# A change to a kernel

A Trainium2 kernel in Tile for eight cores. Each change is traced through the code before it is run; then its result is given, and at the end why.

## The inputs

From the reference program:

~~~python
kernel_name = 'mk_conv_seq_d1_conv_nhwc256_r4_6969c6'
~~~

The reference program's inputs, by name, type and shape, before any split over the cores:

~~~text
x: bfloat16 [16, 56, 56, 64]
L0_conv_mask_h: bfloat16 [8, 56, 56]
L0_conv_mask_w: bfloat16 [8, 56, 56]
L0_conv_pos_w: bfloat16 [3, 3, 1, 64]
L0_conv_pos_b: bfloat16 [64]
L0_conv_ln1_g: bfloat16 [64]
L0_conv_ln1_b: bfloat16 [64]
L0_conv_q_w: bfloat16 [64, 64]
L0_conv_q_b: bfloat16 [64]
L0_conv_k_w: bfloat16 [64, 64]
L0_conv_k_b: bfloat16 [64]
L0_conv_v_w: bfloat16 [64, 64]
L0_conv_v_b: bfloat16 [64]
L0_conv_lepe_w: bfloat16 [5, 5, 1, 64]
L0_conv_lepe_b: bfloat16 [64]
L0_conv_out_w: bfloat16 [64, 64]
L0_conv_out_b: bfloat16 [64]
L0_conv_ln2_g: bfloat16 [64]
L0_conv_ln2_b: bfloat16 [64]
L0_conv_fc1_w: bfloat16 [64, 256]
L0_conv_fc1_b: bfloat16 [256]
L0_conv_fc2_w: bfloat16 [256, 64]
L0_conv_fc2_b: bfloat16 [64]
~~~

## The kernel

This version passes the check below.

~~~python
from concourse import mybir, bass
from concourse.libnrt import PhysicalAddress, get_dma_mask_from_physical, logical_to_physical_core_id
from concourse.kernels.custom_comms.operand import DstId, remote_transfer
AF = mybir.ActivationFunctionType
ALU = mybir.AluOpType
AX = mybir.AxisListType
BF = mybir.dt.bfloat16
F32 = mybir.dt.float32
H = 56
NH = 8
CH = 8
NCH = 7
TOK = CH * H
EPS = 1e-6
SCALE = 8 ** -0.5
RANKS = 8
def to_rank0(node_id_4, logical):
    phys = lambda lg: logical_to_physical_core_id(lg, node_id_4, trn_type="TRN2")
    me = logical % RANKS
    dst = phys(logical - me)
    masks = [get_dma_mask_from_physical(phys(logical - me + r), dst) for r in range(RANKS)]
    return me, dst, masks[me], sum(bin(m).count("1") for m in masks)
def input_shard_spec():
    return {"x": (("core_a", "core_b", "hbm"), None, None, None)}
def kernel(tc, ins, outs):
    nc = tc.nc
    g = lambda n: ins["L0_conv_" + n][tuple(slice(None) for _ in ins["L0_conv_" + n].shape)]
    out = outs[0]
    mm = nc.tensor.matmul
    V = nc.vector
    S = nc.scalar
    P_ = nc.gpsimd
    E_ = mybir.EngineType
    with (
        tc.sbuf_pool(name="cst", bufs=1) as cst,
        tc.sbuf_pool(name="big", bufs=1) as big,
        tc.sbuf_pool(name="wk", bufs=2) as wk,
        tc.sbuf_pool(name="pp", bufs=4) as ppool,
    ):
        lgcm = tc.psum_pool(name="lg", bufs=2)
        lgp = lgcm.__enter__()
        apcm = tc.psum_pool(name="ap", bufs=4)
        msp = apcm.__enter__()
        mansched = tc.manual_schedule(engines={E_.PE, E_.Activation, E_.DVE})
        mansched.__enter__()
        xt = big.tile([112, 56, 64], BF, name="xt")
        xsrc = ins["x"][:, :, :, :].rearrange("b h w c -> (b h) w c")
        nc.sync.dma_start(out=xt[:, 0:28, :], in_=xsrc[:, 0:28, :])
        nc.sync.dma_start(out=xt[:, 28:56, :], in_=xsrc[:, 28:56, :])
        vrow = {}
        def ld(tile_, base, names, eng):
            r = 0
            for n in names:
                src = g(n)
                if n in ("pos_w", "lepe_w"):
                    src, cnt = src.rearrange("a b o c -> (a b o) c"), (9 if n == "pos_w" else 25)
                elif n == "fc1_b":
                    src, cnt = src.rearrange("(m f) -> m f", m=4), 4
                else:
                    src, cnt = src[None, :], 1
                eng.dma_start(out=tile_[r:r + cnt, 0, :], in_=src)
                vrow[n] = base + r
                r += cnt
        rows0 = cst.tile([10, 2, 64], BF, name="rows0")
        rows1 = cst.tile([5, 2, 64], BF, name="rows1")
        rows2 = cst.tile([34, 2, 64], BF, name="rows2")
        w64 = cst.tile([64, 3, 64], BF, name="w64")
        w64l = cst.tile([64, 5, 64], BF, name="w64l")
        mq = cst.tile([128, 8, 56], BF, name="mq")
        w2s = cst.tile([128, 2, 64], BF, name="w2s")
        ld(rows0, 0, ["pos_w", "pos_b"], S)
        S.preload_act_table_set("natural_log_exp_and_others")
        ld(rows1, 10, ["ln1_g", "ln1_b", "q_b", "k_b", "v_b"], S)
        ident = cst.tile([128, 128], BF, name="ident")
        V.memset(ident[:], 1.0)
        P_.affine_select(out=ident[:], in_=ident[:], compare_op=ALU.is_equal, fill=0.0, base=0,
                         pattern=[[-1, 128]], channel_multiplier=1)
        V.memset(mq[32:64], 0.0)
        V.memset(mq[96:128], 0.0)
        nc.sync.dma_start(out=mq[0:56], in_=g("mask_w").rearrange("n q k -> q n k"))
        nc.sync.dma_start(out=mq[64:120], in_=g("mask_h").rearrange("n q k -> q n k"))
        for i, n in enumerate(["q_w", "k_w", "v_w"]):
            nc.sync.dma_start(out=w64[:, i, :], in_=g(n)[:, :])
        ld(rows2, 15, ["lepe_w", "lepe_b", "out_b", "ln2_g", "ln2_b", "fc1_b", "fc2_b"], nc.sync)
        nc.sync.dma_start(out=w64l[:, 0, :], in_=g("out_w")[:, :])
        nc.sync.dma_start(out=w64l[:, 1:5, :], in_=g("fc1_w").rearrange("c (m f) -> c m f", m=4))
        nc.sync.dma_start(out=w2s[:], in_=g("fc2_w").rearrange("(m f) c -> f m c", m=2))
        hm = cst.tile([128, 4], F32, name="hm")
        P_.memset(hm[:], 1.0)
        for k in range(4):
            hv = hm[32 * k:32 * k + 32, :]
            P_.affine_select(out=hv, in_=hv, compare_op=ALU.is_ge, fill=0.0, base=0,
                             pattern=[[-8, 4]], channel_multiplier=1)
            P_.affine_select(out=hv, in_=hv, compare_op=ALU.is_ge, fill=0.0, base=7,
                             pattern=[[8, 4]], channel_multiplier=-1)
        attcm = tc.sbuf_pool(name="att", bufs=1)
        att = attcm.__enter__()
        kt = att.tile([128, 64, 64], BF, name="kt")
        qe = att.tile([128, 4, 56, 56], BF, name="qe")
        eq = cst.tile([128, 8, 2, 64], BF, name="eq")
        dwl = cst.tile([128, 2, 3, 3, 128], BF, name="dwl")
        obd = cst.tile([128, 128], BF, name="obd")
        wo4 = cst.tile([128, 4, 2, 64], BF, name="wo4")
        f1 = cst.tile([128, 2, 128], BF, name="f1")
        xp = [big.tile([128, 58, 30], BF, name=f"xp{i}") for i in range(2)]
        vp = big.tile([128, 2, 2, 30, 30], BF, name="vp")
        vs = [att.tile([128, CH, 272], BF, name=f"vs{i}") for i in range(NCH)]
        for sl in (vp[:, :, :, 0:1, :], vp[:, :, :, 29:30, :], vp[:, :, :, 1:29, 0:1], vp[:, :, :, 1:29, 29:30]):
            P_.memset(sl, 0.0)
        P_.memset(kt[:, 0:56, 56:64], 0.0)
        P_.memset(kt[:, 56:64, :], 0.0)
        P_.memset(eq[:, :, :, 56:64], 0.0)
        P_.memset(vs[0][:].rearrange("p a b -> p (a b)").bitcast(F32), 0.0)
        P_.memset(dwl[:].rearrange("p a b c d -> p (a b c d)").bitcast(F32), 0.0)
        for t in vs[1:]:
            P_.memset(t[:].rearrange("p a b -> p (a b)").bitcast(F32), 0.0)
        P_.memset(obd[:], 0.0)
        P_.memset(wo4[:], 0.0)
        warm = msp.tile([128, 4, 128], F32, name="warm", tag="ms")
        def warmup(n):
            for k in range(n):
                mm(warm[:, k % 4], lhsT=ident[:], rhs=ident[:], start=True, stop=True)
        vec = cst.tile([128, 49], F32, name="vec")
        vecb = cst.tile([128, 49], BF, name="vecb")
        vc = lambda n, k=0: vec[:, vrow[n] + k:vrow[n] + k + 1]
        vcb = lambda n, k=0: vecb[:, vrow[n] + k:vrow[n] + k + 1]
        def vecprep(tile_, n, base, dup=True):
            if dup:
                V.tensor_copy(tile_[:, 1, :], tile_[:, 0, :])
            pv = msp.tile([128, 48], F32, name="pv", tag="ms")
            mm(pv[:, 0:n], lhsT=tile_[:], rhs=ident[0:n, 0:n], start=True, stop=True)
            V.tensor_copy(vec[:, base:base + n], pv[:, 0:n])
            V.tensor_copy(vecb[:, base:base + n], pv[:, 0:n])
        for t in xp:
            for sl in (t[:, 0:1, :], t[:, 57:58, :], t[:, 1:57, 0:1], t[:, 1:57, 29:30]):
                V.memset(sl, 0.0)
        dwp = cst.tile([128, 2, 2, 3, 64], BF, name="dwp")
        V.memset(dwp[:].rearrange("p a b c d -> p (a b c d)").bitcast(F32), 0.0)
        avg = cst.tile([128, 128], BF, name="avg")
        V.memset(avg[:], 0.0)
        V.memset(avg[0:64, 0:64], 1.0 / 64)
        V.memset(avg[64:128, 64:128], 1.0 / 64)
        od = cst.tile([128, 2, 2, 2, 8], BF, name="od")
        V.memset(od[:], 0.0)
        for n2 in range(2):
            V.memset(od[0:64, n2, 0, n2, :], 1.0)
            V.memset(od[64:128, n2, 1, n2, :], 1.0)
        eps_t = cst.tile([128, 1], F32, name="eps_t")
        V.memset(eps_t[:], EPS)
        qbd = cst.tile([128, 128], BF, name="qbd")
        kbd = cst.tile([128, 128], BF, name="kbd")
        rid = cst.tile([128, 2, 64], BF, name="rid")
        for t in (qbd, kbd, rid):
            V.memset(t[:], 0.0)
        iid = cst.tile([128, 64], BF, name="iid")
        V.tensor_tensor(iid[:], ident[:, 0:64], ident[:, 64:128], ALU.add)
        for p in range(2):
            V.tensor_copy(rid[64 * p:64 * p + 64, p, :], iid[64 * p:64 * p + 64, :])
        cen = cst.tile([128, 128], BF, name="cen")
        V.tensor_tensor(cen[:], ident[:], avg[:], ALU.subtract)
        id2 = cst.tile([64, 2, 64], BF, name="id2")
        V.tensor_copy(id2[:, 0, :], ident[0:64, 0:64])
        V.tensor_copy(id2[:, 1, :], ident[0:64, 0:64])
        identp = cst.tile([128, 4, 2, 16], BF, name="identp")
        V.tensor_copy(identp[:], ident[:].rearrange("p (i j r) -> p j i r", i=2, j=4))
        def diag(eng, dst, a, K, dx, base):
            hs = slice(64 * a, 64 * a + 64)
            src = vecb[hs, base:base + K * K].rearrange("p (y x) -> p y x", y=K)[:, :, dx:dx + 1]
            eng.tensor_tensor(dst, iid[hs].unsqueeze(1).to_broadcast([64, K, 64]),
                              src.to_broadcast([64, K, 64]), ALU.mult)
        def xpose(q):
            ps = msp.tile([128, 4, 2, 56], F32, name="ms", tag="ms")
            for k in range(4):
                w2 = 4 * q + k
                mm(ps[:, k], lhsT=xt[:, 2 * w2:2 * w2 + 2, :], rhs=ident[0:112, 0:112], start=True, stop=True)
            for i in range(2):
                o_ = xp[i][:, 1:57, 1 + 4 * q:5 + 4 * q].rearrange("p h w -> p w h")
                if i == 0 and q < 3:
                    V.tensor_copy(o_, ps[:, :, i, :])
                else:
                    S.copy(o_, ps[:, :, i, :])
        warmup(20)
        for q in range(3):
            xpose(q)
        vecprep(rows0, 10, 0)
        for q in range(3, 7):
            xpose(q)
        for p in range(2):
            for dx in range(3):
                wpos = p + dx - 1
                pair, a = wpos // 2, wpos % 2
                s = pair + 1 if p == 0 else pair
                diag(V, dwp[64 * a:64 * a + 64, p, s], a, 3, dx, vrow["pos_w"])
        wraw = cst.tile([128, 8, 64], BF, name="wraw")
        wgt = cst.tile([128, 7, 64], BF, name="wgt")
        vg = cst.tile([128, 64], BF, name="vg")
        fb = cst.tile([128, 8], F32, name="fb")
        fbv = cst.tile([128, 2], F32, name="fbv")
        def dense1():
            vecprep(rows1, 5, 10)
            pw = msp.tile([128, 192], F32, name="pw", tag="ms")
            mm(pw[:], lhsT=id2[:], rhs=w64[:], start=True, stop=True)
            V.tensor_copy(wraw[:, 0:3, :], pw[:].rearrange("p (a b) -> p a b", a=3))
            V.tensor_scalar(wgt[:, 0:3, :], wraw[:, 0:3, :], vc("ln1_g"), None, ALU.mult)
        def dense2():
            pwc = msp.tile([128, 3, 64], F32, name="pwc", tag="ms")
            mm(pwc[:], lhsT=cen[:], rhs=wgt[:, 0:3, :], start=True, stop=True)
            pb = msp.tile([128, 8], F32, name="pb", tag="ms")
            for i in range(2):
                hs = slice(64 * i, 64 * i + 64)
                for k in range(3):
                    mm(pb[hs, k:k + 1], lhsT=wraw[hs, k, :], rhs=vcb("ln1_b")[hs], start=True, stop=True)
            for i in range(2):
                hs = slice(64 * i, 64 * i + 64)
                V.tensor_copy(qbd[hs, hs], pwc[hs, 0, :])
                V.tensor_scalar(kbd[hs, hs], pwc[hs, 1, :], SCALE, None, ALU.mult)
            V.tensor_copy(vg[:], pwc[:, 2, :])
            V.tensor_tensor(fb[:, 0:3], pb[:, 0:3], vec[:, vrow["q_b"]:vrow["q_b"] + 3], ALU.add)
            V.tensor_scalar(fb[:, 1:2], fb[:, 1:2], SCALE, None, ALU.mult)
        def dense3():
            wr = cst.tile([64, 2, 4, 32], BF, name="wr")
            rr1 = cst.tile([5, 2, 4, 32], BF, name="rr1")
            for t_, s_ in ((wr, wraw[0:64, 2, :]), (rr1, rows1[:, 0, :])):
                k = t_.shape[0]
                V.tensor_copy(t_[:], s_.rearrange("p (b c) -> p b c", b=2).unsqueeze(2).to_broadcast([k, 2, 4, 32]))
            pb = msp.tile([128, 2], F32, name="pb2", tag="ms")
            for b in range(2):
                o_ = pb[:, b:b + 1]
                mm(o_, lhsT=wr[:, b].rearrange("p q c -> p (q c)"), rhs=vcb("ln1_b")[0:64], start=True, stop=False)
                mm(o_, lhsT=rr1[:, b].rearrange("p q c -> p (q c)"), rhs=ident[0:5, 4:5], start=False, stop=True)
            V.tensor_copy(fbv[:], pb[:])
        mmax = cst.tile([128, 8], F32, name="mmax")
        msub = cst.tile([128, 8, 56], F32, name="msub")
        et = [cst.tile([128, 8, 56], BF, name=f"et{ax}") for ax in range(2)]
        def mask1():
            V.tensor_reduce(mmax[:], mq[:], axis=AX.X, op=ALU.max)
            V.tensor_tensor(msub[:], mq[:], mmax[:].unsqueeze(2).to_broadcast([128, 8, 56]), ALU.subtract)
            S.activation(eq[:, :, 0, 0:56], msub[:], AF.Exp)
            P_.tensor_copy(eq[:, :, 1, 0:56], eq[:, :, 0, 0:56])
        def mask2(ax):
            pe_ = msp.tile([128, 8, 56], F32, name="pe", tag="ms")
            hs = slice(64 * ax, 64 * ax + 56)
            for n in range(8):
                mm(pe_[:, n], lhsT=eq[hs, n], rhs=ident[hs, hs], start=True, stop=True)
            V.tensor_copy(et[ax][:], pe_[:])
        dense1()
        kvb = cst.tile([128, 1], BF, name="kvb")
        ob = cst.tile([128, 1], F32, name="ob")
        operm = cst.tile([128, 128], BF, name="operm")
        vl = cst.tile([128, 2, 26], F32, name="vl")
        vlb = cst.tile([128, 2, 26], BF, name="vlb")
        rl = cst.tile([26, 2, 4, 32], BF, name="rl")
        def rowdup():
            V.tensor_copy(rows2[:, 1, :], rows2[:, 0, :])
            V.tensor_copy(rl[:], rows2[0:26, 0, :].rearrange("p (b c) -> p b c", b=2).unsqueeze(2).to_broadcast([26, 2, 4, 32]))
        def late0():
            vecprep(rows2, 34, 15, dup=False)
            pv = msp.tile([128, 2, 26], F32, name="pv", tag="ms")
            for b in range(2):
                mm(pv[:, b], lhsT=rl[:, b].rearrange("p q c -> p (q c)"), rhs=ident[0:26, 0:26], start=True, stop=True)
            V.tensor_copy(vl[:], pv[:])
            V.tensor_copy(vlb[:], pv[:])
            P_.tensor_copy(id4[:], ident[0:64, 0:64].rearrange("p (b c) -> p b c", b=2).unsqueeze(2).to_broadcast([64, 2, 4, 32]))
            iq = cst.tile([128, 32], BF, name="iq")
            P_.tensor_tensor(iq[:], iid[:, 0:32], iid[:, 32:64], ALU.add)
            span = lambda d: (slice(0, 3), 0, 3) if d == 0 else (slice(0, 2), 1, 2) if d == 1 else (slice(1, 3), 1, 2)
            for b in range(2):
                for sub in range(16):
                    sy, sx, py, px = sub >> 3, sub >> 2 & 1, sub >> 1 & 1, sub & 1
                    q, o = 2 * sy + sx, 2 * py + px
                    (ys, k0, ny), (xs, j0, nx) = span(sy - py), span(sx - px)
                    hs = slice(32 * q, 32 * q + 32)
                    src = vlb[hs, b, 0:25].rearrange("p (y x) -> p y x", y=5)[:, k0::2, j0::2]
                    shp = [32, ny, nx, 32]
                    P_.tensor_tensor(dwl[hs, b, ys, xs, 32 * o:32 * o + 32],
                                     iq[hs].unsqueeze(1).unsqueeze(1).to_broadcast(shp),
                                     src.unsqueeze(3).to_broadcast(shp), ALU.mult)
        def late1():
            pw = ptp.tile([128, 320], F32, name="pw", tag="pt")
            mm(pw[:], lhsT=id2[:], rhs=w64l[:], start=True, stop=True)
            V.tensor_copy(wraw[:, 3:8, :], pw[:].rearrange("p (a b) -> p a b", a=5))
            V.tensor_scalar(wgt[:, 3:7, :], wraw[:, 4:8, :], vc("ln2_g"), None, ALU.mult)
        def late2():
            pwc = ptp.tile([128, 4, 64], F32, name="pwc", tag="pt")
            mm(pwc[:], lhsT=cen[:], rhs=wgt[:, 3:7, :], start=True, stop=True)
            V.tensor_copy(f1[:].rearrange("p m f -> p (m f)"), pwc[:].rearrange("p a b -> p (a b)"))
            for i in range(2):
                hs = slice(64 * i, 64 * i + 64)
                V.tensor_copy(obd[hs, hs], wraw[hs, 3, :])
        def late3():
            pb = ptp.tile([128, 2], F32, name="pb", tag="pt")
            for m in range(2):
                mm(pb[:, m:m + 1], lhsT=wraw[0:64, 4 + 2 * m:6 + 2 * m, :].rearrange("p a b -> p (a b)"),
                   rhs=vcb("ln2_b")[0:64], start=True, stop=True)
            r = vrow["fc1_b"]
            for h in range(2):
                hs = slice(64 * h, 64 * h + 64)
                V.tensor_tensor(fb[hs, 3:5], pb[hs, :], vec[hs, r + h:r + h + 3:2], ALU.add)
            V.tensor_copy(kvb[:], fb[:, 2:3])
        def late4():
            po = ptp.tile([128, 132], F32, name="po", tag="pt")
            mm(po[:, 0:1], lhsT=obd[:], rhs=kvb[:], start=True, stop=True)
            mm(po[:, 4:132], lhsT=identp[:], rhs=obd[:], start=True, stop=True)
            V.tensor_tensor(ob[:], po[:, 0:1], vc("out_b"), ALU.add)
            V.tensor_copy(operm[:], po[:, 4:132])
        id4 = cst.tile([64, 2, 4, 32], BF, name="id4")
        def late5():
            pw = ptp.tile([128, 2, 64], F32, name="pw4", tag="pt")
            for b in range(2):
                mm(pw[:, b], lhsT=id4[:, b].rearrange("p q c -> p (q c)"), rhs=w64l[:, 0, :], start=True, stop=True)
            for q in range(4):
                V.tensor_copy(wo4[32 * q:32 * q + 32, q], pw[32 * q:32 * q + 32])
        x1 = big.tile([128, 56, 56], BF, name="x1")
        vw = big.tile([128, 56, 56], BF, name="vw")
        x2 = big.tile([128, 56, 56], BF, name="x2")
        xh2 = big.tile([128, 56, 56], BF, name="xh2")
        st = {}
        def stats_c(src, key, pc=None):
            if pc is None:
                pc = msp.tile([128, TOK], F32, name="pc", tag="ms")[:]
            mm(pc, lhsT=cen[:], rhs=src, start=True, stop=True)
            def square():
                sq = wk.tile([128, TOK], BF, name="sq", bufs=3)
                S.activation(sq[:], pc, AF.Square)
                st["sq", key] = sq
            return square
        def stats_v(key, pvv=None):
            if pvv is None:
                pvv = msp.tile([128, TOK], F32, name="pvv", tag="ms")[:]
            mm(pvv, lhsT=avg[:], rhs=st["sq", key][:], start=True, stop=True)
            def rstd():
                lv = wk.tile([128, TOK], F32, name="lv")
                S.activation(lv[:], pvv, AF.Ln, bias=eps_t[:])
                rs = wk.tile([128, TOK], BF, name="rs", bufs=3)
                S.activation(rs[:], lv[:], AF.Exp, scale=-0.5)
                st["rs", key] = rs
            return rstd
        x1f = lambda c: x1[:, CH * c:CH * c + CH, :].rearrange("p h w -> p (h w)")
        def a_conv(c, p):
            r0 = CH * c
            if p == 0:
                st["px", c] = msp.tile([128, 2, CH, 28], F32, name="px", tag="ms")
            px = st["px", c]
            mats = []
            for s in range(2):
                pair = s - 1 if p == 0 else s
                for dy in range(3):
                    mats.append((dwp[:, p, s, dy, :], dy, pair))
            mats.append((rid[:, p, :], 1, 0))
            for k, (wt, dy, pair) in enumerate(mats):
                for i in range(2):
                    mm(px[64 * i:64 * i + 64, p], lhsT=wt,
                       rhs=xp[i][:, r0 + dy:r0 + dy + CH, 1 + pair:29 + pair],
                       start=(k == 0), stop=(k == len(mats) - 1))
        def a_x1(c):
            x1v = x1[:, CH * c:CH * c + CH, :].rearrange("p h (w a) -> p a h w", a=2)
            V.tensor_scalar(x1v, st["px", c][:], vc("pos_b"), None, ALU.add)
        def a_norm(c):
            xh = wk.tile([128, CH, 56], BF, name="xh")
            V.tensor_tensor(xh[:].rearrange("p h w -> p (h w)"), x1f(c), st["rs", c][:], ALU.mult)
            st["xh", c] = xh
        def a_qk(c):
            r0 = CH * c
            xhf = st["xh", c][:].rearrange("p h w -> p (h w)")
            lg = lgp.tile([128, 2, 512], F32, name="lg")
            pq, pk = lg[:, 0, 0:TOK], lg[:, 1, 0:TOK]
            mm(pq, lhsT=qbd[:], rhs=xhf, start=True, stop=True)
            qb_ = wk.tile([128, CH, 56], BF, name="qb")
            st["qb", c] = qb_
            mm(pk, lhsT=kbd[:], rhs=xhf, start=True, stop=True)
            V.tensor_scalar(qb_[:].rearrange("p h w -> p (h w)"), pq, fb[:, 0:1], None, ALU.add)
            V.tensor_scalar(kt[:, r0:r0 + CH, 0:56], pk.rearrange("p (h w) -> p h w", h=CH), fb[:, 1:2], None, ALU.add)
        def a_qe(c, ns):
            for n in ns:
                V.tensor_scalar(qe[:, n, CH * c:CH * c + CH, :], st["qb", c][:], hm[:, n:n + 1], None, ALU.mult)
        def a_v1(c):
            xh = st["xh", c]
            pv_ = msp.tile([128, CH, 64], F32, name="pv_", tag="ms")
            for rr in range(CH):
                for i in range(2):
                    hs = slice(64 * i, 64 * i + 64)
                    mm(pv_[64 * i:64 * i + 56, rr], lhsT=xh[hs, rr, :], rhs=vg[hs, :], start=True, stop=True)
            st["pv", c] = pv_
        def a_v2(c):
            xh = st["xh", c]
            lg = lgp.tile([128, 2, 512], F32, name="lg")
            pvp = lg[:, :, 0:224].rearrange("p i (b y x) -> p i b y x", b=2, y=4)
            for b in range(2):
                for q in range(4):
                    for i in range(2):
                        hs = slice(64 * i, 64 * i + 64)
                        mm(pvp[32 * q:32 * q + 32, i, b], lhsT=vg[hs, 32 * b:32 * b + 32],
                           rhs=xh[hs].rearrange("p (y a) (x e) -> p a e y x", a=2, e=2)[:, q // 2, q % 2],
                           start=True, stop=True)
            st["pvp", c] = pvp
        def a_vp(c):
            for b in range(2):
                S.activation(vp[:, :, b, 1 + 4 * c:5 + 4 * c, 1:29], st["pvp", c][:, :, b], AF.Identity, bias=fbv[:, b:b + 1])
        def vevac(vst, pv_, copy, imgs=(0, 1)):
            for i in imgs:
                hs = slice(64 * i, 64 * i + 56)
                o_ = vst[hs].rearrange("p r (n x) -> p r n x", n=2)[:, :, :, 0:128]
                o_ = o_.rearrange("p r n (j y) -> p r n j y", j=4)[:, :, :, :, 16 * i:16 * i + 8]
                copy(o_, pv_[hs].rearrange("p r (j n y) -> p r n j y", j=4, n=2))
        def logits(ax, r0, p2, pr):
            lg = lgp.tile([128, 2, 512], F32, name="lg")
            for rr in range(2):
                r = r0 + rr
                for hf in range(2):
                    for im in range(2):
                        ps_ = slice(64 * im + 32 * hf, 64 * im + 32 * hf + 32)
                        if ax == 0:
                            lhsT, rhs = kt[ps_, r, :], qe[ps_, :, r, :]
                        else:
                            lhsT, rhs = kt[ps_, :, r], qe[ps_, :, :, r]
                        mm(lg[64 * im:64 * im + 64, hf, 224 * rr:224 * rr + 224], lhsT=lhsT, rhs=rhs,
                           start=True, stop=True)
            p1 = ppool.tile([128, 2, 448], BF, name="p1", bufs=4)
            S.activation(p1[:], lg[:, :, 0:448], AF.Exp)
            def mult():
                e = et[ax][:].rearrange("p (a n) q -> p a (n q)", a=2).unsqueeze(2).to_broadcast([128, 2, 2, 224])
                V.tensor_tensor(p2[:, :, 2 * pr:2 * pr + 2, :], p1[:].rearrange("p a (r x) -> p a r x", r=2), e, ALU.mult)
            return mult
        def av(p2, vst, row, nd):
            for rr in range(4):
                for n2 in range(2):
                    for j in range(4):
                        x0 = 56 * (2 * (j % 2) + n2)
                        mm(nd[32 * j:32 * j + 32, 0, rr, :],
                           lhsT=vst[:, row + rr, 128 * n2 + 32 * j:128 * n2 + 32 * j + 32],
                           rhs=p2[:, j // 2, rr, x0:x0 + 56], start=(n2 == 0), stop=(n2 == 1))
            for n2 in range(2):
                for j in range(4):
                    x0 = 56 * (2 * (j % 2) + n2)
                    mm(nd[32 * j:32 * j + 32, 1, :, :], lhsT=od[:, n2],
                       rhs=p2[:, j // 2, :, x0:x0 + 56], start=(n2 == 0), stop=(n2 == 1))
        def norm1(nd):
            ls = wk.tile([128, 4, 56], F32, name="ls")
            S.activation(ls[:], nd[:, 1], AF.Ln)
            return ls
        def norm2(nd, ls, dst):
            rr_ = wk.tile([128, 4, 56], F32, name="rr")
            S.activation(rr_[:], ls[:], AF.Exp, scale=-1.0)
            V.tensor_tensor(dst, nd[:, 0], rr_[:], ALU.mult)
        def lepe_steps(pool_, tag, u):
            i, b, hf = u & 1, u >> 1 & 1, u >> 2
            pl = pool_.tile([128, 14, 28], F32, name="pl", tag=tag)
            for k in range(9):
                by, bx = divmod(k, 3)
                mm(pl[:], lhsT=dwl[:, b, by, bx], rhs=vp[:, i, b, by + 14 * hf:by + 14 * hf + 14, bx:bx + 28],
                   start=(k == 0), stop=(k == 8))
                if k == 8:
                    V.tensor_scalar(lep[:, i, b, :, 14 * hf:14 * hf + 14].rearrange("p x y -> p y x"),
                                    pl[:], vl[:, b, 25:26], None, ALU.add)
                yield k
        units = list(range(8))
        def filling():
            while units:
                yield from lepe_steps(plp, "pl", units.pop(0))
                if st.get("hphase"):
                    yield None
        filler = filling()
        def fill(n):
            for _ in range(n):
                if next(filler, None) is None and n < 1000:
                    return
        identv = ident[:].rearrange("p (j i r) -> p i j r", j=4, i=2)
        def h_v(c):
            pt = ptp.tile([128, CH, 64], F32, name="pt", tag="pt")
            for k in range(CH):
                w = CH * c + k
                for i in range(2):
                    mm(pt[64 * i:64 * i + 56, k], lhsT=vw[:, w, :], rhs=identv[:, i], start=True, stop=True)
            st["pt", c] = pt
        ot = big.tile([128, 56, 56], BF, name="ot")
        x2f = lambda c: x2[:, CH * c:CH * c + CH, :].rearrange("p w h -> p (w h)")
        def t1a(c):
            w0 = CH * c
            pool_, tag = (ptp, "pt") if c > 1 and c % 2 else (plp, "pl")
            pp_ = pool_.tile([128, CH, 56], F32, name="pp_", tag=tag)
            mm(pp_[:], lhsT=operm[:], rhs=ot[:, w0:w0 + CH, :], start=True, stop=False)
            ppv = pp_[:].rearrange("p (x e) (y a) -> p a e x y", e=2, a=2)
            for b in range(2):
                for q in range(4):
                    for i in range(2):
                        mm(ppv[64 * i:64 * i + 64, q // 2, q % 2], lhsT=wo4[:, q, b, :],
                           rhs=lep[:, i, b, 4 * c:4 * c + 4, :], start=False, stop=(b == 1 and q == 3))
            V.scalar_tensor_tensor(x2[:, w0:w0 + CH, :], pp_[:], ob[:, 0:1],
                                   x1[:, :, w0:w0 + CH].rearrange("p h w -> p w h"), ALU.add, ALU.add)
        def t1d(c):
            V.tensor_tensor(xh2[:, CH * c:CH * c + CH, :].rearrange("p w h -> p (w h)"), x2f(c), st["rs", ("t", c)][:], ALU.mult)
        lep = big.tile([128, 2, 2, 28, 28], BF, name="lep")
        NG = 2 * NCH
        p2s = {}
        def do_logits(n):
            g, pr = divmod(n, 2)
            ax, m = divmod(g, NG)
            if pr == 0:
                p2s[g] = ppool.tile([128, 2, 4, 224], BF, name="p2", bufs=5)
            return logits(ax, 4 * m + 2 * pr, p2s[g], pr)
        for t in range(NCH):
            c, b, z = t, t - 1, t - 2
            a_conv(c, 0)
            a_conv(c, 1)
            if b >= 0:
                stats_v(b)()
            a_x1(c)
            if z >= 0:
                a_qk(z)
                a_v1(z)
            sq_ = stats_c(x1f(c), c)
            sq_()
            if z >= 0:
                a_v2(z)
                a_vp(z)
            if b >= 0:
                a_norm(b)
            if z >= 0:
                a_qe(z, range(4))
                vevac(vs[z], st["pv", z], S.copy)
            if t == 0:
                dense2()
            if t == 1:
                dense3()
                rowdup()
                mask1()
            if t == 2:
                late0()
            if t in (3, 4):
                mask2(t - 3)
        b, z = NCH - 1, NCH - 2
        first = lepe_steps(msp, "ms", units.pop(0))
        step3 = lambda: [next(first) for _ in range(3)]
        stats_v(b)()
        a_qk(z)
        a_v1(z)
        a_v2(z)
        a_vp(z)
        m0 = do_logits(0)
        a_norm(b)
        a_qe(z, range(4))
        a_qk(b)
        m0()
        a_v1(b)
        vevac(vs[z], st["pv", z], S.copy)
        m1 = do_logits(1)
        a_v2(b)
        a_vp(b)
        step3()
        a_qe(b, (0, 1))
        m1()
        m2 = do_logits(2)
        step3()
        vevac(vs[b], st["pv", b], S.copy)
        a_qe(b, (2, 3))
        m2()
        m3 = do_logits(3)
        step3()
        m3()
        apcm.__exit__(None, None, None)
        ndcm = tc.psum_pool(name="nd", bufs=2, reuse_waits="tile")
        ndp = ndcm.__enter__()
        plcm = tc.psum_pool(name="pl", bufs=1, reuse_waits="tile")
        plp = plcm.__enter__()
        ptcm = tc.psum_pool(name="pt", bufs=1, reuse_waits="tile")
        ptp = ptcm.__enter__()
        nds = {}
        def do_av(g):
            nds[g] = ndp.tile([128, 2, 4, 56], F32, name="nd")
            av(p2s.pop(g), vs[g % NG // 2], 4 * (g % 2), nds[g])
        def do_norm1(g):
            nds[g] = nds[g], norm1(nds[g])
        def do_norm2(g):
            ax, m = divmod(g, NG)
            dst = vw[:, :, 4 * m:4 * m + 4].rearrange("p w h -> p h w") if ax == 0 else ot[:, 4 * m:4 * m + 4, :]
            norm2(*nds.pop(g), dst)
        def t1step(t):
            if t < NCH:
                t1a(t)
            if 0 <= t - 3 < NCH:
                t1d(t - 3)
            if 1 <= t <= NCH + 1:
                lg = lgp.tile([128, 2, 512], F32, name="lg")
                acts = []
                if t - 1 < NCH:
                    acts.append(stats_c(x2f(t - 1), ("t", t - 1), lg[:, 0, 0:TOK]))
                if 0 <= t - 2:
                    acts.append(stats_v(("t", t - 2), lg[:, 1, 0:TOK]))
                for f in acts:
                    f()
            if t >= NCH:
                warm = plp.tile([128, TOK], F32, name="warm2", tag="pl")
                for _ in range(4):
                    mm(warm[:], lhsT=ident[:], rhs=x2f(0), start=True, stop=True)
        sched = {}
        N2 = 4 * NG
        for a in range(2 * NG):
            n0 = 2 * a + 3 if a < NG else min(2 * a + 8, N2 + a - 2 * NG + 4)
            d1, d2 = (1, 2) if n0 < N2 else (1, 1)
            for d, f in ((0, do_av), (d1, do_norm1), (d2, do_norm2)):
                sched.setdefault(n0 + d, []).append((f, a))
        for t in range(NCH + 3):
            sched.setdefault(N2 - 1 if t == 0 else N2 - 1 + t if t < 6 else N2 + t - 1, []).append((t1step, t))
        for c in range(NCH):
            n0 = min(2 * (NG + 2 * c + 2) + 1, N2 - 1)
            sched.setdefault(n0, []).append((h_v, c))
            for i in range(2):
                sched.setdefault(n0 + i, []).append((lambda c, i=i: vevac(vs[c], st["pt", c], V.tensor_copy, (i,)), c))
        for k, f in enumerate((late1, late2, late3, late4, late5)):
            sched.setdefault(4 + 3 * k, []).append((lambda _, f=f: f(), 0))
        for n in range(3, max(sched) + 1):
            if 4 <= n < 4 * NG:
                do_logits(n)()
            if n == N2 - 1:
                fill(1000)
            for f, a in sched.get(n, ()):
                f(a)
            if n == 2 * NG:
                st["hphase"] = True
            if n < 2 * NG and n % 2 == 0:
                fill(3 + n // 2 % 2)
            elif n >= 2 * NG and n % 2 == 1:
                fill(2 + n % 4 // 3)
        ptcm.__exit__(None, None, None)
        plcm.__exit__(None, None, None)
        ndcm.__exit__(None, None, None)
        prcm = tc.psum_pool(name="pr", bufs=2, reuse_waits="tile")
        prp = prcm.__enter__()
        attcm.__exit__(None, None, None)
        latecm = tc.sbuf_pool(name="late", bufs=1, reuse_waits="tile")
        late = latecm.__enter__()
        res = [late.tile([112, 2, 4, 64], BF, name=f"res{c}") for c in range(NCH)]
        ev = [late.tile([112, RANKS, 512], BF, name=f"ev{c}") for c in range(NCH)]
        outv = out[:, :, :, :].rearrange("b h w c -> h b (w c)")
        def fc1(c, m):
            if m == 0:
                st["gl", c] = late.tile([128, 2, 2, TOK], BF, name="gl", bufs=2)
            lg = lgp.tile([128, 2, 512], F32, name="lg")
            for i in range(2):
                hs = slice(64 * i, 64 * i + 64)
                mm(lg[:, i, 0:TOK], lhsT=f1[hs, m, :], rhs=xh2[hs, CH * c:CH * c + CH, :], start=True, stop=True)
            S.activation(st["gl", c][:, m], lg[:, :, 0:TOK], AF.Gelu, bias=fb[:, 3 + m:4 + m])
        def fc2(c):
            gl = st["gl", c]
            pr = prp.tile([128, 4, 2, 56], F32, name="pr")
            perm = lambda ap: ap.rearrange("p (a k) h -> p k a h", a=2)
            for m in range(3):
                for i in range(2):
                    o_ = pr[64 * i:64 * i + 64]
                    if m < 2:
                        mm(o_, lhsT=w2s[:, m, :], rhs=perm(gl[:, m, i, :].rearrange("p (w h) -> p w h", w=CH)),
                           start=(m == 0), stop=False)
                    else:
                        mm(o_, lhsT=ident[:, 64 * i:64 * i + 64], rhs=perm(x2[:, CH * c:CH * c + CH, :]),
                           start=False, stop=True)
            rc = late.tile([128, 4, 2, 56], BF, name="rc", bufs=2)
            V.tensor_scalar(rc[:], pr[:], vc("fc2_b"), None, ALU.add)
            st["rc", c] = rc
        def fin(c):
            rc = st["rc", c]
            pT = prp.tile([128, 4, 128], F32, name="pT")
            for k in range(4):
                mm(pT[0:112, k], lhsT=rc[:, k].rearrange("p a h -> p (a h)"), rhs=ident[:], start=True, stop=True)
            V.tensor_copy(res[c][:].rearrange("p b k c -> p k b c"), pT[0:112].rearrange("p k (b c) -> p k b c", b=2))
        def send(cc, c):
            for arm in tc.SwitchCoreId([E_.Pool, E_.SP], n=256):
                me, dst, mask, total = to_rank0(arm.node_id_4 & 1, arm.logical % 128)
                pa = PhysicalAddress.from_phys(dst)
                cc.remote_dma_fused([remote_transfer(
                    dst_ids=[DstId(rid=arm.pa.rid, pnc=pa.pnc)], dma_engine_mask=mask,
                    remote_sem=cc.sems[c].sem, src=res[c][:].rearrange("p b k c -> p (b k c)"), dst=ev[c][:, me, :])])
                if me == 0:
                    cc.wait_inc(cc.sems[c], total, acquire=[ev[c][:]])
                    for a in range(2):
                        x0 = 64 * (CH * c + 4 * a)
                        nc.sync.dma_start(out=outv[:, :, x0:x0 + 256],
                                          in_=ev[c][56 * a:56 * a + 56].rearrange("p r (b x) -> p (r b) x", b=2))
        with tc.collective(replica_groups=[list(range(RANKS))], shared_outs=[t[:] for t in ev], sems=NCH) as cc:
            for c in range(NCH + 2):
                if c < NCH:
                    fc1(c, 0)
                if 0 <= c - 2:
                    fin(c - 2)
                if c < NCH:
                    fc1(c, 1)
                if 0 <= c - 1 < NCH:
                    fc2(c - 1)
                if c >= 2:
                    send(cc, c - 2)
        mansched.__exit__(None, None, None)
        latecm.__exit__(None, None, None)
        prcm.__exit__(None, None, None)
        lgcm.__exit__(None, None, None)
~~~

## The check

Each version is built for the chip and then run in the instruction-level simulator with its race detector on. The run must end, and the outputs must be finite and agree with the reference within bounds. A version can fail by a data race, a semaphore race, a deadlock, NaN or inf, wrong values, a read of memory that it has not written, or a refusal by the build. The simulator fills memory that was never written with NaN and refuses most reads of bytes that still belong to an earlier tile. Tile gives a tile its slot at its first write; tiles of one tag take their slots in the order in which the code first writes them, while other ready work may be reordered; a deadlock over slots is found when the kernel is built.

## Change 1, to the kernel above

~~~diff
--- before.py
+++ after.py
@@ -476,7 +476,7 @@
         x2f = lambda c: x2[:, CH * c:CH * c + CH, :].rearrange("p w h -> p (w h)")
         def t1a(c):
             w0 = CH * c
-            pool_, tag = (ptp, "pt") if c > 1 and c % 2 else (plp, "pl")
+            pool_, tag = (ptp, "pt") if c > 2 and c % 2 else (plp, "pl")
             pp_ = pool_.tile([128, CH, 56], F32, name="pp_", tag=tag)
             mm(pp_[:], lhsT=operm[:], rhs=ot[:, w0:w0 + CH, :], start=True, stop=False)
             ppv = pp_[:].rearrange("p (x e) (y a) -> p a e x y", e=2, a=2)
@@ -575,20 +575,18 @@
             dst = vw[:, :, 4 * m:4 * m + 4].rearrange("p w h -> p h w") if ax == 0 else ot[:, 4 * m:4 * m + 4, :]
             norm2(*nds.pop(g), dst)
         def t1step(t):
-            if t < NCH:
-                t1a(t)
-            if 0 <= t - 3 < NCH:
-                t1d(t - 3)
-            if 1 <= t <= NCH + 1:
+            if 0 <= t - 2 < NCH:
+                t1d(t - 2)
+            if t <= NCH:
                 lg = lgp.tile([128, 2, 512], F32, name="lg")
                 acts = []
-                if t - 1 < NCH:
-                    acts.append(stats_c(x2f(t - 1), ("t", t - 1), lg[:, 0, 0:TOK]))
-                if 0 <= t - 2:
-                    acts.append(stats_v(("t", t - 2), lg[:, 1, 0:TOK]))
+                if t < NCH:
+                    acts.append(stats_c(x2f(t), ("t", t), lg[:, 0, 0:TOK]))
+                if 0 <= t - 1:
+                    acts.append(stats_v(("t", t - 1), lg[:, 1, 0:TOK]))
                 for f in acts:
                     f()
-            if t >= NCH:
+            if t >= NCH - 1:
                 warm = plp.tile([128, TOK], F32, name="warm2", tag="pl")
                 for _ in range(4):
                     mm(warm[:], lhsT=ident[:], rhs=x2f(0), start=True, stop=True)
@@ -599,8 +597,10 @@
             d1, d2 = (1, 2) if n0 < N2 else (1, 1)
             for d, f in ((0, do_av), (d1, do_norm1), (d2, do_norm2)):
                 sched.setdefault(n0 + d, []).append((f, a))
-        for t in range(NCH + 3):
-            sched.setdefault(N2 - 1 if t == 0 else N2 - 1 + t if t < 6 else N2 + t - 1, []).append((t1step, t))
+        for t in range(NCH + 2):
+            sched.setdefault(N2 + t, []).append((t1step, t))
+        for c, n0 in enumerate((N2 - 3, N2 - 1, N2, N2 + 1, N2 + 2, N2 + 3, N2 + 5)):
+            sched.setdefault(n0, []).append((t1a, c))
         for c in range(NCH):
             n0 = min(2 * (NG + 2 * c + 2) + 1, N2 - 1)
             sched.setdefault(n0, []).append((h_v, c))
@@ -611,16 +611,16 @@
         for n in range(3, max(sched) + 1):
             if 4 <= n < 4 * NG:
                 do_logits(n)()
-            if n == N2 - 1:
+            if n == N2 - 5:
                 fill(1000)
             for f, a in sched.get(n, ()):
                 f(a)
             if n == 2 * NG:
                 st["hphase"] = True
             if n < 2 * NG and n % 2 == 0:
-                fill(3 + n // 2 % 2)
+                fill(3)
             elif n >= 2 * NG and n % 2 == 1:
-                fill(2 + n % 4 // 3)
+                fill(3)
         ptcm.__exit__(None, None, None)
         plcm.__exit__(None, None, None)
         ndcm.__exit__(None, None, None)
~~~

### Trace

1. The diff, in order.
   - `t1a`: the condition moves from `c > 1` to `c > 2`. Only odd `c` uses tag "pt", so the set {3, 5} is the same under both conditions (2 is even).
   - `t1step`: the `t1a` call leaves. `t1d` takes lag 2, `stats_c` lag 0, `stats_v` lag 1. `warm2` (tag "pl") starts at t = 6. Tiles touched: `lg` slots, `sq`, `rs`, `xh2`.
   - Schedule: `t1step(t)` sits at N2+t for t = 0..8, and `t1a(c)` at seven listed steps. Touches `ot`, `lep`, `x2`, "pl", "pt".
   - Main loop: `fill(1000)` moves from N2-1 to N2-5, and both fill counts become 3. Touches the "pl" tiles and `lep`.

2. Constants: NCH = 7, NG = 14, N2 = 56. The `t1a` steps are 53, 55, 56, 57, 58, 59, 61 for c = 0..6; `t1step` runs at 56..64. The old maximum was 56+9-1 = 64 and the new one is 56+8 = 64, so the loop length is unchanged.

3. Is every `ot` row written before `t1a(c)` reads it? It reads `ot[:, w0:w0 + CH, :]`, eight rows, written by `do_norm2` of a = 14+2c and 15+2c (four rows each).
   - For a ≥ 14, n0 = min(2a+8, a+32). a = 15: n0 = 38, norm2 at 40; `t1a(0)` at 53.
   - a = 17: norm2 at 44, against 55. a = 19: norm2 at 48, against 56. a = 21: n0 = 50, norm2 at 52, against 57.
   - a = 23: n0 = 54, norm2 at 56, against `t1a(4)` at 58.
   - a = 24: n0 = 56 with (1, 1), norm2 at 57. a = 25: n0 = 57, norm2 at 58; `t1a(5)` at 59.
   - a = 26: norm2 at 59. a = 27: n0 = 59, norm2 at 60; `t1a(6)` at 61.
   Every write precedes its read in the code, so Tile sees each dependency.

4. Is `lep` complete by step 53? `t1a(0)` reads `lep[:, i, b, 0:4, :]` for both i, both b and the full last axis, so all eight units are needed. Unit 0 is finished by the three `step3()` calls. Seven remain, 63 matmul yields.
   - Even n = 4..26 gives 12 steps of 3, 36 yields, exactly four units.
   - `hphase` is set at n = 28. At 29 the generator resumes, meets `yield None`, and `fill(3)` returns. Steps 31, 33, 35 do a unit; 37 returns on None; 39, 41, 43 do a unit; 45 returns on None; 47 and 49 do six of nine.
   - At 51, `fill(1000)` runs before the step's scheduled functions. Because `n < 1000` is false it does not stop on None, so the last three matmuls and the `tensor_scalar` into `lep` are issued. Later calls of `fill(3)` find the generator empty.
   All of `lep` is written two steps before the first reader.

5. Can the single "pl" slot block? Its tiles in order: the lepe units (last evacuated at 51), `pp_` of c = 0 (53), 1 (55), 2 (56), 4 (58), 6 (61), then `warm2` at 62, 63, 64. Each `pp_` is written by PE and read by the `scalar_tensor_tensor` issued right after it, so its release does not depend on a later instruction. `warm2` has no reader and is released after its matmuls. No tile of the tag is open when the next is first written; a cycle cannot form.

6. And the single "pt" slot? `late1`..`late5` use it at 4..16. `h_v(c)` is at 33, 37, 41, 45, 49, 53, 55, with `vevac` at the same step for i = 0 and the next for i = 1. `h_v(5)` is last read at 54, before `h_v(6)` at 55. `h_v(6)` is last read at 56; `t1a(3)` takes the slot at 57 and `t1a(5)` at 59. Each previous reader is earlier in the code. `t1a(2)` at 56 uses "pl", which matters because "pt" is still held at that moment by the code's order; the parity condition keeps it away.

7. Does `stats_c(x2f(t))` see a written `x2`? It runs at 56+t; the `t1a` steps are 53, 55, 56, 57, 58, 59, 61 against 56, 57, 58, 59, 60, 61, 62. Strictly earlier for each, so the in-step list order (where `t1step` precedes `t1a`) does no harm. At 56 the list is norm2(23), av(24), `t1step(0)`, `t1a(2)`, `vevac`.

8. Dictionary keys. At t, `stats_v(("t", t - 1), ...)` uses `sq` made by `square` at t-1; the first trip (t = 0) skips it, and t = 7 runs only `stats_v` of 6. `t1d(t - 2)` uses `rs` made at t-1; t = 2 takes key 0, t = 8 takes key 6. All seven `xh2` chunks are written, and `fc1` reads them after the loop. The `sq` and `rs` tags have three buffers and at most two live, so no wait on a later use arises.

9. `lg` slots: `do_logits` stops at n = 55, then one `lg` per `t1step` for t = 0..7. Bank 0 holds `lg[:, 0, 0:TOK]` and bank 1 holds `lg[:, 1, 0:TOK]`: 448·4 = 1792 B each within 2048 B. The Trainium skill's PSUM page says a `first_mm` clears bits over its own 2 KiB bank, so the two groups do not disturb each other. t = 0 leaves bank 1 unwritten, and nothing reads it.

10. Do the `nd` slots and accumulation groups change with `t1a` now mixed among logits? `nd` keeps two buffers: at 57 norm(24) comes before av(25), at 58 norm(25) before av(26). Banks: lg 4 + nd 2 + pl 1 + pt 1 = 8. A `pp_` group has a bank to itself, opens with `start=True` over all 128 partitions, and is issued whole, so nothing on PE splits it.

11. Other operands of the earlier `t1a(0)`: `operm`, `ob` (late4 at 13) and `wo4` (late5 at 16) are long written. `x1` is complete from the first phase. `warm2` at t = 6 reads `x2f(0)`, written at 53. The later `vs` reuse of att memory comes after av(27) at 59, as its release demands. Remote DMA semaphores are untouched, and no new operand form, engine or shape appears.

12. Weighing: the riskiest access is `t1a(6)` at 61 against norm2(27) at 60, with `t1step(6)` at 62. The line `enumerate((N2 - 3, N2 - 1, N2, N2 + 1, N2 + 2, N2 + 3, N2 + 5))` keeps both gaps at one step. The earlier `lep` reads are closed by `if n == N2 - 5: fill(1000)`. The arithmetic itself is unchanged. No fault was found; the version is expected to pass.

Verdict before the run: it passes the check (chance of passing: 94 in 100).

### Result

The version passed the check.

## Why change 1 passed

A near version deadlocked:

~~~text
concourse.bass_interp.DeadlockException: Deadlock detected!
Tile pp__3222 (needed by I-3223, InstMatmult from kernel.py::481) is waiting for a slot of tag 'pt' of pool 'pt' (bufs=1); all of that tag's slots are held by pt_3156.
If the tiles on a line above must be live at the same time, raise bufs= for their tag or give some of them another tag.
Core 0, ins I-3224, InstMatmult from kernel.py::486 deadlocked waiting for instruction I-3223, InstMatmult from kernel.py::481 to start in instruction I-3224
Core 0, ins I-3225, InstMatmult from kernel.py::486 deadlocked waiting for instruction I-3224, InstMatmult from kernel.py::486 to start in instruction I-3225
[cut]
~~~

From that version to this one:

~~~diff
--- before.py
+++ after.py
@@ -477,5 +477,5 @@
         def t1a(c):
             w0 = CH * c
-            pool_, tag = (plp, "pl") if c < 2 or c % 2 else (ptp, "pt")
+            pool_, tag = (ptp, "pt") if c > 2 and c % 2 else (plp, "pl")
             pp_ = pool_.tile([128, CH, 56], F32, name="pp_", tag=tag)
             mm(pp_[:], lhsT=operm[:], rhs=ot[:, w0:w0 + CH, :], start=True, stop=False)
~~~

The tightest place is the single "pt" slot at step N2 = 56. `h_v(6)` takes it at step 55 (`n0 = min(57, 55)`). Its second evacuation, `vevac(...)` with `i = 1`, falls at 56. The schedule list appends `t1a` entries before the `h_v` entries, so at 56 `t1a(2)` is issued before that `vevac`.

`manual_schedule` covers PE and DVE. With `t1a(2)` on "pt", the order would be fixed: its first matmul waits for the slot. Its `scalar_tensor_tensor` on DVE waits for that matmul, and the `vevac` that frees the slot stands behind it on DVE. That is a cycle.

`(ptp, "pt") if c > 2 and c % 2 else (plp, "pl")` sends c = 2 to "pl", whose previous `pp_` (c = 1, step 55) is read by its own `scalar_tensor_tensor` first. "pt" is next taken by c = 3 at 57, after the `vevac`.

The near version sent even c from 2 on to "pt". Its message has `pp__3222` waiting for 'pt' held by `pt_3156`. The first `pp_` on 'pt' in that version is c = 2, and the tile of the tag just before it is that of `h_v(6)`, so these are the two. The deciding rule, from the code and the message: in a one-slot tag, the last reader of the old tile must not stand, in its engine's fixed order, behind an instruction that waits for the next tile.

On a chip. No chip run of this version is shown, and a pass in the simulator leaves that open.

The trace in hindsight. The forecast was right. Step 6 decided it: it placed the last read of `h_v(6)`'s tile at 56, noted that "pt" was still held there in code order, and put `t1a(2)` on "pl" with c = 3 taking "pt" at 57. Step 5 completed it by showing that no "pl" tile stays open. The near version's message confirms the hazard of step 6. The run settles the tight `ot` to `t1a` to `t1step` order of steps 3 and 7 and the `lep` count of step 4 for the simulator only; step 12 named that order the riskiest access, while the near run shows the "pt" slot to be the closer edge.

To carry over. When a consumer that shares a one-slot PSUM tag is moved to other schedule steps under manual scheduling, compare its place in each step's issue list with the last read of the tile then holding the slot, including the order within one step.
